# A change to a kernel

A Trainium2 kernel in raw Bass. Each change is traced through the code before it is run; then its result is given, and at the end why.

## The inputs

From the reference program:

~~~python
kernel_name = 'mk_gnn_resnorm_d2_gnn_r8_b397a4'
~~~

The reference program's inputs, by name, type and shape:

~~~text
x: float32 [2500, 256]
src: int32 [80000]
dst: int32 [80000]
edge_attr_64: float32 [80000, 64]
edge_type_8: int32 [80000]
L0_gnn_basis: float32 [4, 256, 256]
L0_gnn_comp: float32 [8, 4]
L0_gnn_loop_weight: float32 [256, 256]
L0_gnn_bias_param: float32 [256]
L1_gnn_W1: float32 [320, 256]
L1_gnn_b1: float32 [256]
L1_gnn_W2: float32 [256, 256]
L1_gnn_b2: float32 [256]
L1_gnn_Wg: float32 [320, 256]
L1_gnn_bg: float32 [256]
L1_gnn_gamma: float32 [256]
L1_gnn_beta: float32 [256]
~~~

## The kernel

This version passes the check below. Parts that the changes do not touch are left out, as marked.

~~~python
from contextlib import ExitStack
import concourse.bass as bass
from concourse import mybir
F32 = mybir.dt.float32
F32R = mybir.dt.float32r
I32 = mybir.dt.int32
ALU = mybir.AluOpType
ACT = mybir.ActivationFunctionType
AX = mybir.AxisListType
P = 128
GROUP = 5
RING0 = 5
PERIOD = 25
NODES_PER = 4
DRAIN0 = 12
BATCH = 4
WIN = 32
NODE_TILE = 125
EPS = 1e-5
def build(nc, x, xT, src, dst, etype, edge_T, basis, comp, loop_w, bias0,
          W1, b1, W2, b2, Wg, bg, gamma, beta, out):
    N, D = x.shape
    G = src.shape[0]
    TILES = G * GROUP
    DE = edge_T.shape[0]
    NB, NR = basis.shape[0], comp.shape[0]
    C = D // P
    NT = N // NODE_TILE
    PAIRS = G // 2
    NWIN = 2 * -(-N // (2 * WIN))
    NPAD = NWIN * WIN
    KB = C * NB
    BATCHES = NT // BATCH
    assert G % 2 == 1 and NT * NODE_TILE == N and NT % BATCH == 0 and 2 * DE == P and KB == 8
    assert G == NT // NODES_PER * PERIOD and PERIOD == RING0 * (NODES_PER + 1)
    GE = GROUP * P
    h_table = nc.dram_tensor("node_table", [N, 2 * D], F32, kind="Internal").ap()
    x1_dram = nc.dram_tensor("x1_rows", [N, D], F32, kind="Internal").ap()
    xb_dram = nc.dram_tensor("x1_beta_rows", [N, D], F32, kind="Internal").ap()
    ctx = ExitStack()
    with ctx:
        def sb(name, shape, dt=F32):
            return ctx.enter_context(nc.sbuf_tensor(name, shape, dt))
        def sem(name):
            return ctx.enter_context(nc.semaphore(name))
        bank = [ctx.enter_context(nc.psum_tensor(f"bank{i}", [P, 512], F32)) for i in range(8)]
        ident = sb("ident", [P, P])
# ... lines 48 to 60 left out
        basis_sb = sb("basis_sb", [P, KB, D])
        loop_sb = sb("loop_sb", [P, C, D])
        comp_bc = sb("comp_bc", [P, NR * NB])
        comp_T = sb("comp_T", [P, NB, NR])
        bias0_row = sb("bias0_row", [1, D])
        ones_f = sb("ones_f", [1, P])
# ... lines 67 to 76 left out
        gamma_bc = sb("gamma_bc", [P, D])
        beta_bc = sb("beta_bc", [P, D])
        sumT1 = sb("sumT1", [P, C, NPAD])
        hot_r = sb("hot_r", [P, 2, GROUP, WIN], F32R)
        xT_s = sb("xT_s", [P, C, NODE_TILE])
# ... lines 82 to 87 left out
        eps = sb("eps", [P, 1])
        ctx0 = ExitStack()
        with ctx0:
            def sb0(name, shape, dt=F32):
                return ctx0.enter_context(nc.sbuf_tensor(name, shape, dt))
# ... lines 93 to 100 left out
            with ExitStack() as ctx_i:
                iota_i = ctx_i.enter_context(nc.sbuf_tensor("iota_i", [P, NPAD], I32))
                dst_i = ctx_i.enter_context(nc.sbuf_tensor("dst_i", [P, TILES], I32))
                typ_i = ctx_i.enter_context(nc.sbuf_tensor("typ_i", [P, TILES], I32))
# ... lines 105 to 116 left out
        f_x = sb("f_x", [P, NT, D])
        f_xb = sb("f_xb", [P, NT, D])
        f_sum = sb("f_sum", [P, 2, C, BATCH * NODE_TILE])
        rows = sb("rows", [P, 2 * GROUP, 2 * D])
        f_stats = sb("f_stats", [P, BATCH, 6])
        f_mv = sb("f_mv", [P, 2, NT, 2])
        f_std = sb("f_std", [P, 2, NT, 1])
        f_rstd = sb("f_rstd", [P, 2, NT, 1])
        f_shift = sb("f_shift", [P, 2, NT, 1])
        ident_set, iota_set, consts = sem("ident_set"), sem("iota_set"), sem("consts")
        edges_in, weights_in, b2_in = sem("edges_in"), sem("weights_in"), sem("b2_in")
# ... lines 128 to 141 left out
        xT_in = sem("xT_in")
        staged, mixed, stats_ready, var_ready, std_ready, rstd_ready = (
            sem("staged"), sem("mixed"), sem("stats_ready"), sem("var_ready"), sem("std_ready"), sem("rstd_ready"))
        x1_ready, x1_turned, x1T_ready = sem("x1_ready"), sem("x1_turned"), sem("x1T_ready")
# ... lines 146 to 151 left out
        z_ready, pre_ready, gate_ready, turned = (
            sem("z_ready"), sem("pre_ready"), sem("gate_ready"), sem("turned"))
# ... lines 154 to 156 left out
        hot1_ready, sum1_ready, sum1_kept, sum1_turned, sum1_added, layer1_summed = (
            sem("hot1_ready"), sem("sum1_ready"), sem("sum1_kept"), sem("sum1_turned"), sem("sum1_added"),
            sem("layer1_summed"))
        x1_in, xb_in = sem("x1_in"), sem("xb_in")
        sum_staged, sum_turned, fy_ready, fz_ready, fr_ready = (
            sem(s) for s in ("sum_staged", "sum_turned", "fy_ready", "fz_ready", "fr_ready"))
        fstats_ready, fvar_ready, fstd_ready, frstd_ready, fshift_ready, fnorm_ready = (
            [sem(f"{s}{h}") for h in range(2)]
            for s in ("fstats_ready", "fvar_ready", "fstd_ready", "frstd_ready", "fshift_ready", "fnorm_ready"))
        passed = sem("passed")
        out_done = sem("out_done")
        def static(v):
            return isinstance(v, int)
# ... lines 170 to 177 left out
        def slot0(q):
            return (0, 1, 0, 1, 2)[q % RING0]
# ... lines 180 to 187 left out
        def group0_at(u, i):
            if static(i) and i >= G // PERIOD:
                return None
            return PERIOD * i + u, u % RING0
        def node0_at(u, i, lag):
            v = u - lag
            if v < 0:
                v, i = v + PERIOD, i - 1
            if v % RING0 or v == 0:
                return None
            n = NODES_PER * i + v // RING0 - 2
            return None if static(n) and not 0 <= n < NT else n
        def groups_before(n, i, m):
            return PERIOD * i + RING0 * (m + 2 + (m == NODES_PER - 1))
        def batches(first_lag, last_lag):
            return range(-first_lag, BATCHES + last_lag)
        def batch_at(time, lag):
            return time - lag if 0 <= time - lag < BATCHES else None
        def in_batch(b):
            return slice(BATCH * b, BATCH * (b + 1))
        def ticks(eng, tick):
            for i in range(2):
                for k in range(2 * GROUP):
                    tick(k, i)
            with eng.Fori(2, PAIRS) as i:
                for k in range(2 * GROUP):
                    tick(k, i)
            for k in range(3 * GROUP + 1):
                tick(k, PAIRS)
        def tile_at(k, i, lag):
            if static(i) and not 0 <= 2 * GROUP * i + k - lag < TILES:
                return None
            return 2 * GROUP * i + (k - lag), (k - lag) % (2 * GROUP), (k - lag) % GROUP, (k - lag) % 2
        def group_at(k, i, lag):
            at = tile_at(k, i, lag)
            if at is None or (k - lag) % GROUP:
                return None
            return 2 * i + (k - lag) // GROUP, ((k - lag) // GROUP) % 2
        def settle(eng):
            eng.sem_inc(passed, 1)
        def nodes(n):
            return bass.ds(n * NODE_TILE, NODE_TILE)
        block = ctx.enter_context(nc.Block())
        @block.sync
        def _(sp):
            sp.dma_start(dst_i[:, :], dst).then_inc(edges_in, 16)
            sp.dma_start(typ_i[:, :], etype).then_inc(edges_in, 16)
            sp.dma_start(comp_bc[:, :],
                         comp.rearrange("(o r) b -> o (r b)", o=1).to_broadcast([P, NR * NB])).then_inc(edges_in, 16)
            def load_src0(q, g, i):
                if not (static(g) and g < RING0):
                    sp.wait_ge(x_in[q], 16 * GROUP * i)
                sp.dma_start(src_slot[:, q, :], src[g, :, :]).then_inc(src0_in[q], 16)
            rounds(sp, RING0, load_src0)
            sp.wait_ge(layer0_summed, 1)
            sp.wait_ge(staged, NT)
            def load_edges(q, g, i):
                if not (static(g) and g < 2):
                    for j in range(GROUP):
                        sp.wait_ge(row_in[q * GROUP + j], 16 * i)
                sp.dma_start(src_slot[:, q, :], src[g, :, :]).then_inc(src1_in[q], 16)
                if not (static(g) and g < 2):
                    sp.wait_ge(edge_split, 2 * (g - 1))
                for half in range(2):
                    sp.dma_start(edge_f[half * DE:(half + 1) * DE, q, :],
                                 edge_T[:, bass.ds(g * GE, GE)]).then_inc(edge_in[q], 16)
            def by_tile(rows_dram):
                return rows_dram.rearrange("(n p) d -> p n d", p=NODE_TILE)
            third = PAIRS // 3
            for q in range(2):
                load_edges(q, q, 0)
            for at in range(3):
                with sp.Fori(max(1, at * third), PAIRS if at == 2 else (at + 1) * third) as i:
                    for q in range(2):
                        load_edges(q, 2 * i + q, i)
                if at == 0:
                    sp.wait_ge(x1_out, 16 * NT)
                    sp.dma_start(f_x[0:NODE_TILE, :, :], by_tile(x1_dram)).then_inc(x1_in, 16)
                if at == 1:
                    sp.wait_ge(xb_out, 16 * NT)
                    sp.dma_start(f_xb[0:NODE_TILE, :, :], by_tile(xb_dram)).then_inc(xb_in, 16)
            load_edges(0, G - 1, PAIRS)
            for b in range(BATCHES):
                sp.wait_ge(fnorm_ready[1], BATCH * (b + 1))
                sp.dma_start(by_tile(out)[:, in_batch(b), :], f_x[0:NODE_TILE, in_batch(b), :]).then_inc(out_done, 16)
            sp.wait_ge(out_done, 16 * BATCHES)
        @block.gpsimd
        def _(pool):
            pool.memset(ident[:, :], 0.0).then_inc(pool_zeroed, 1)
            pool.iota(iota_i[:, :], [[1, NPAD]], base=0, channel_multiplier=0).then_inc(iota_set, 1)
            pool.wait_ge(pool_zeroed, 1)
            pool.affine_select(out=ident[:, :], in_=ident[:, :], compare_op=ALU.not_equal, fill=1.0,
                               base=0, pattern=[[-1, P]], channel_multiplier=1).then_inc(ident_set, 1)
            def gather_x(q, g, i):
                pool.wait_ge(src0_in[q], 16 * (i + 1))
                if not (static(g) and g < RING0):
                    pool.wait_ge(x_used, g - (RING0 - 1))
                    settle(pool)
                for j in range(GROUP):
                    pool.indirect_dma_start(
                        out=x_rows[:, q * GROUP + j, :], out_offset=None, in_=x,
                        in_offset=bass.IndirectOffsetOnAxis(ap=src_slot[:, q, j:j + 1], axis=0)).then_inc(x_in[q], 16)
            rounds(pool, RING0, gather_x)
            pool.wait_ge(table_out, 16 * NT)
            pool.wait_ge(x1_out, 16 * NT)
            pool.wait_ge(xb_out, 16 * NT)
            def gather_row(k, i, lag):
                t, ten, five, _ = tile_at(k, i, lag)
                if at := group_at(k, i, lag):
                    pool.wait_ge(src1_in[at[1]], 16 * (i + (k - lag) // (2 * GROUP) + 1))
                    settle(pool)
                if not (static(t) and t < 2 * GROUP):
                    pool.wait_ge(msg_ready, t - (2 * GROUP - 1))
                    settle(pool)
                pool.indirect_dma_start(
                    out=rows[:, ten, :], out_offset=None, in_=h_table,
                    in_offset=bass.IndirectOffsetOnAxis(ap=src_slot[:, ten // GROUP, five:five + 1], axis=0)
                ).then_inc(row_in[ten], 16)
            def tick(k, i):
                if tile_at(k, i, -GROUP):
                    gather_row(k, i, -GROUP)
                at = tile_at(k, i, 6)
                if at and at[2] % 2 == 0:
                    t, ten, five, _ = at
                    pool.wait_ge(msg_hi_ready, t + 1)
                    pool.tensor_tensor(msg_lo[:, ten, :], msg[:, five, :], msg_hi[:, ten, :].bitcast(F32),
                                       ALU.subtract).then_inc(lo_by_pool, 1)
            for t in range(GROUP):
                gather_row(t, 0, 0)
            ticks(pool, tick)
            pool.wait_ge(weights_in, 16 * 16)
            for b in range(BATCHES):
                pool.wait_ge(fnorm_ready[0], BATCH * (b + 1))
                normed = f_x[0:NODE_TILE, in_batch(b), :]
                pool.tensor_tensor(
                    normed, normed,
                    gamma_bc[0:NODE_TILE, :].rearrange("p (o d) -> p o d", o=1).to_broadcast([NODE_TILE, BATCH, D]),
                    ALU.mult).then_inc(fz_ready, 1)
        @block.scalar
        def _(act):
            def row(v, n):
                return v.rearrange("(o n) -> o n", o=1).to_broadcast([P, n])
            act.wait_ge(consts, 5)
            for k in range(2, KB):
                act.activation(sumT0[:, k, :], zero[:, 0:1].to_broadcast([P, NPAD]), ACT.Copy).then_inc(sums_zero, 1)
            b2_row = b2.rearrange("(o n) -> o n", o=1)
            for to, at in [
# ... lines 335 to 350 left out
            ]:
                act.dma_start(to, at).then_inc(weights_in, 16)
            act.dma_start(b2_two[32:33, :], b2_row).then_inc(b2_in, 16)
            for c in range(C):
                act.activation(sumT1[:, c, :], zero[:, 0:1].to_broadcast([P, NPAD]), ACT.Copy).then_inc(sums_zero, 1)
            act.wait_ge(plan_ready, 2)
            widest = act.value_load(span_i[0:1, 0:1], min_val=0, max_val=N)
            T = NODE_TILE
            def begin(n):
                if not (static(n) and n == 0):
                    act.wait_ge(mixed, n)
                act.dma_start(xT_s[:, :, :], xT[:, :, nodes(n)]).then_inc(xT_in, 16)
                act.activation(stage[:, :, :], sumT0[:, :, nodes(n)], ACT.Copy).then_inc(staged, 1)
            def dense(n):
                act.wait_ge(var_ready, n + 1)
                act.activation(std[0:T, :], mv[0:T, 1:2], ACT.Sqrt, bias=eps[0:T, 0:1]).then_inc(std_ready, 1)
                act.wait_ge(x1_ready, n + 1)
                act.dma_start(x1_dram[nodes(n), :], x1_s[0:T, :]).then_inc(x1_out, 16)
                act.wait_ge(x1_turned, n + 1)
                if not (static(n) and n == 0):
                    act.wait_ge(table_mm, n)
                act.activation(x1T[:, :, :].rearrange("p c n -> p (c n)"), bank[1][:, 0:C * T],
                               ACT.Copy).then_inc(x1T_ready, 1)
            def store_table(n):
                act.wait_ge(xb_ready, n + 1)
                act.dma_start(xb_dram[nodes(n), :], xb_s[0:T, :]).then_inc(xb_out, 16)
                act.wait_ge(table_ready, n + 1)
                act.dma_start(h_table[nodes(n), :], table_s[0:T, :]).then_inc(table_out, 16)
            with act.If(widest < WIN):
                def tile(n, i, m):
                    dense(n)
                    if not (static(n) and n == NT - 1):
                        i, m = (i, m + 1) if m < NODES_PER - 1 else (i + 1, 0)
                        before = groups_before(n + 1, i, m)
                        act.wait_ge(sum0_added, min(before, G) if static(before) else before)
                        begin(n + 1)
                    store_table(n)
                act.wait_ge(sum0_added, groups_before(0, 0, 0))
                begin(0)
                for m in range(NODES_PER):
# ... lines 391 to 396 left out
            with act.Else():
                act.wait_ge(layer0_summed, 1)
                begin(0)
                dense(0)
                store_table(0)
                with act.Fori(1, NT) as n:
                    begin(n)
                    dense(n)
                    store_table(n)
            def split_hi(g, q, i):
                act.wait_ge(edge_in[q], 32 * (i + 1))
                if not (static(g) and g < 2):
                    act.wait_ge(z_ready, GROUP * (g - 1))
                act.activation(edge_r[:, q, :], edge_f[:, q, :], ACT.Copy).then_inc(edge_hi, 1)
            split_hi(0, 0, 0)
            split_hi(1, 1, 0)
            def layer1(windows):
                def keep(s):
                    act.wait_ge(sum1_ready, s + 1)
                    if not (static(s) and s == 0):
                        act.wait_ge(sum1_turned, s)
                    act.activation(sum_rows[:, :], bank[6][0:WIN, 0:D], ACT.Copy).then_inc(sum1_kept, 1)
                def tick(k, i):
                    at = group_at(k, i, -GROUP)
                    if at and not (static(at[0]) and at[0] < 2):
                        split_hi(*at, i + (k + GROUP) // (2 * GROUP))
                    if at := tile_at(k, i, 1):
                        t, ten, _, _ = at
                        act.wait_ge(pre_ready, t + 1)
                        act.activation(rows[:, ten, D:2 * D], rows[:, ten, D:2 * D], ACT.Sigmoid).then_inc(gate_ready, 1)
                    if at := tile_at(k, i, 5):
                        t, ten, five, _ = at
                        if (at := group_at(k, i, 5)) and not (static(at[0]) and at[0] < 2):
                            act.wait_ge(sum1_ready, (at[0] - 1) * windows)
                        act.wait_ge(msg_ready, t + 1)
                        act.activation(msg_hi[:, ten, :], msg[:, five, :], ACT.Copy).then_inc(msg_hi_ready, 1)
                    if at := tile_at(k, i, 1):
                        t, _, five, two = at
                        act.wait_ge(turned, t + 1)
                        if not (static(t) and t < GROUP):
                            act.wait_ge(core_ready, t - (GROUP - 1))
                        act.activation(h_hi[:, five, :], bank[2 + two][:, 0:D], ACT.Relu).then_inc(hi_ready, 1)
                    if windows == 1:
                        if at := group_at(k, i, 11):
                            keep(at[0])
                    elif at := group_at(k, i, 11):
                        g, q = at
                        settle(act)
                        if static(g) and g == 0:
                            keep(0)
                        with act.Fori(1 if static(g) and g == 0 else 0, windows) as w:
                            keep(g * windows + w)
                ticks(act, tick)
            with act.If(widest < WIN):
                layer1(1)
            with act.Else():
                layer1(NWIN)
            act.wait_ge(layer1_summed, 1)
            def deviation(h, b):
                act.wait_ge(fvar_ready[h], BATCH * (b + 1))
                act.activation(f_std[0:T, h, in_batch(b), :], f_mv[0:T, h, in_batch(b), 1:2], ACT.Sqrt,
                               bias=eps[0:T, 0:1]).then_inc(fstd_ready[h], 1)
            def norm(h, b):
                act.wait_ge(fshift_ready[h], b + 1)
                for n in range(BATCH * b, BATCH * (b + 1)):
                    act.activation(f_x[0:T, n, :], f_x[0:T, n, :], ACT.Identity, scale=f_rstd[0:T, h, n, :],
                                   bias=f_shift[0:T, h, n, :]).then_inc(fnorm_ready[h], 1)
            for time in batches(1, 3):
                if (b := batch_at(time, -1)) is not None:
                    if b >= 2:
                        act.wait_ge(sum_turned, b - 1)
                    act.activation(f_sum[:, b % 2, :, :], sumT1[:, :, b * BATCH * T:(b + 1) * BATCH * T],
                                   ACT.Copy).then_inc(sum_staged, 1)
                if (b := batch_at(time, 0)) is not None:
                    deviation(0, b)
                if (b := batch_at(time, 3)) is not None:
                    norm(1, b)
                if (b := batch_at(time, 2)) is not None:
                    deviation(1, b)
                if (b := batch_at(time, 0)) is not None:
                    norm(0, b)
        @block.tensor
        def _(pe):
            pe.wait_ge(ident_set, 1)
            pe.wait_ge(ext_ready, 2)
            for s in range(2):
                pe.transpose(bank[s][0:G, 0:P], ext[:, s, 0:G], ident[:, :]).then_inc(ext_turned, 1)
            pe.wait_ge(wide_ready, 2)
            for s in range(2):
                pe.matmul(bank[2 + s][:, 0:G], ext_wide[0:G, s, :], ident[0:G, 0:G]).then_inc(plan_wide, 1)
            pe.wait_ge(plan_ready, 2)
            widest = pe.value_load(span_i[0:1, 0:1], min_val=0, max_val=N)
            T = NODE_TILE
            def mix(n, half):
                if half == 0:
                    pe.wait_ge(staged, n + 1)
                    if static(n) and n == 0:
                        pe.wait_ge(weights_in, 16 * 16)
                    else:
                        pe.wait_ge(x1_ready, n)
                to = bank[0][0:T, 0:D]
                for k in range(half * KB // 2, (half + 1) * KB // 2):
                    pe.matmul(to, stage[:, k, :], basis_sb[:, k, :], start=(k == 0), stop=False)
                if half == 1:
                    pe.wait_ge(xT_in, 16 * (n + 1))
                    pe.matmul(to, ones_f[0:1, 0:T], bias0_row[0:1, :], start=False, stop=False)
                    for c in range(C):
                        pe.matmul(bank[0][0:T, c * P:(c + 1) * P], xT_s[:, c, :], ident[:, :],
                                  start=False, stop=False, skip_group_check=True)
                    for c in range(C):
                        last = pe.matmul(to, xT_s[:, c, :], loop_sb[:, c, :], start=False, stop=(c == C - 1))
                    last.then_inc(mixed, 1)
            def turn_x1(n):
                pe.wait_ge(x1_ready, n + 1)
                if not (static(n) and n == 0):
                    pe.wait_ge(x1T_ready, n)
                for c in range(C):
                    last = pe.transpose(bank[1][:, c * T:(c + 1) * T], x1_s[0:T, c * P:(c + 1) * P], ident[0:T, 0:T])
                last.then_inc(x1_turned, 1)
            def table(n):
                pe.wait_ge(x1T_ready, n + 1)
                if not (static(n) and n == 0):
                    pe.wait_ge(table_ready, n)
                for c in range(C):
                    last = pe.matmul(bank[2][0:T, :], x1T[:, c, :], wx[:, c, :], start=(c == 0), stop=(c == C - 1))
                last.then_inc(table_mm, 1)
            def layer0(windows):
                def step(q, slot, s, first):
                    pe.wait_ge(whot_ready, s + 1)
                    if not first:
# ... lines 527 to 549 left out
                def time(u, i):
                    if at := group0_at(u, i):
                        group(at[1], at[0], PERIOD // RING0 * i + u // RING0)
                    for lag, work in ((1, lambda n: mix(n, 0)), (2, lambda n: mix(n, 1)), (4, turn_x1), (5, table)):
                        if (n := node0_at(u, i, lag)) is not None:
                            work(n)
                def whole(n):
                    mix(n, 0)
                    mix(n, 1)
                    turn_x1(n)
                    table(n)
                if windows == 1:
# ... lines 562 to 569 left out
            with pe.Else():
                layer0(NWIN)
            pe.wait_ge(split_w, 6)
            def layer1(windows):
                def sum_tile(q, slot, j):
                    for part in (msg_hi, msg_lo):
                        last = pe.matmul(bank[6][0:WIN, 0:D], hot_r[:, slot, j, :], part[:, q * GROUP + j, :],
                                         start=(j == 0 and part is msg_hi),
                                         stop=(j == GROUP - 1 and part is msg_lo))
                    if j == GROUP - 1:
                        last.then_inc(sum1_ready, 1)
                def begin(s):
                    pe.wait_ge(hot1_ready, s + 1)
                    if not (static(s) and s == 0):
                        pe.wait_ge(sum1_kept, s)
# ... lines 585 to 588 left out
                def turn(s):
                    pe.wait_ge(sum1_kept, s + 1)
                    if not (static(s) and s == 0):
                        pe.wait_ge(sum1_added, s)
                    settle(pe)
                    for c in range(C):
                        last = pe.transpose(bank[7][:, c * WIN:(c + 1) * WIN], sum_rows[:, c * P:(c + 1) * P],
                                            ident[0:WIN, 0:WIN])
                    last.then_inc(sum1_turned, 1)
# ... lines 598 to 655 left out
                                turn(g * windows + 2 * w + v)
                    if windows == 1 and (at := group_at(k, i, 13)):
                        turn(at[0])
                edge_products(0, 0, 0)
                ticks(pe, tick)
            with pe.If(widest < WIN):
                layer1(1)
            with pe.Else():
                layer1(NWIN)
            for b in range(BATCHES):
                pe.wait_ge(sum_staged, b + 1)
                if b >= 2:
                    pe.wait_ge(fy_ready, 2 * (b - 1))
                for q in range(BATCH):
                    for c in range(C):
                        last = pe.transpose(bank[2 + 2 * (b % 2) + q // 2][0:T, q % 2 * D + c * P:q % 2 * D + (c + 1) * P],
                                            f_sum[:, b % 2, c, q * T:(q + 1) * T], ident[:, :])
                last.then_inc(sum_turned, 1)
        @block.vector
        def _(dve):
            dve.memset(zero[:, :], 0.0).then_inc(consts, 1)
            dve.memset(b2_two[:, :], 0.0).then_inc(consts, 1)
            dve.memset(ones_r[:, :].bitcast(F32), 1.0).then_inc(consts, 1)
            dve.memset(eps[:, :], EPS).then_inc(consts, 1)
            dve.memset(ones_f[:, :], 1.0).then_inc(consts, 1)
            for k in range(2):
                dve.memset(sumT0[:, k, :], 0.0).then_inc(sums_zero, 1)
            dve.wait_ge(edges_in, 48)
            dve.tensor_copy(dst_f[:, :], dst_i[:, :]).then_inc(floats_ready, 1)
# ... lines 685 to 768 left out
                def add(slot, s, base):
                    dve.wait_ge(sum0_ready, s + 1)
                    if not (static(s) and s == 0):
                        dve.wait_ge(sum0_added, s)
                    to = sumT0[:, :, bass.ds(base, WIN)]
                    dve.tensor_tensor(to, to, bank[5 + slot][:, 0:KB * WIN].rearrange("p (k w) -> p k w", k=KB),
                                      ALU.add).then_inc(sum0_added, 1)
# ... lines 776 to 811 left out
                    def whole(n):
                        variance0(n)
                        norm0(n)
                        add_beta(n)
                        table(n)
# ... lines 817 to 835 left out
            T = NODE_TILE
# ... lines 837 to 851 left out
            def add_beta(n):
                if not (static(n) and n == 0):
                    dve.wait_ge(xb_out, 16 * n)
                dve.wait_ge(x1_ready, n + 1)
                dve.tensor_tensor(xb_s[0:T, :], x1_s[0:T, :], beta_bc[0:T, :], ALU.add).then_inc(xb_ready, 1)
            def table(n):
                dve.wait_ge(table_mm, n + 1)
                if not (static(n) and n == 0):
                    dve.wait_ge(table_out, 16 * n)
                dve.tensor_tensor(table_s[0:T, :], bank[2][0:T, :], bx_bc[0:T, :], ALU.add).then_inc(table_ready, 1)
            with dve.If(widest < WIN):
                layer0(1)
            with dve.Else():
                layer0(NWIN)
            dve.wait_ge(sums_zero, KB + C)
            def split_lo(g, q, half):
                dve.wait_ge(edge_hi, g + 1)
                at = slice(half * GE // 2, (half + 1) * GE // 2)
                dve.tensor_tensor(edge_r[DE:P, q, at], edge_f[DE:P, q, at], edge_r[DE:P, q, at].bitcast(F32),
                                  ALU.subtract).then_inc(edge_split, 1)
            def layer1(windows):
                split_lo(0, 0, 0)
                split_lo(0, 0, 1)
                def hot1(slot, g, s, window, first):
                    if not first:
                        dve.wait_ge(sum1_ready, s - 1)
                    make_hot(hot_r[:, slot, :, :], g, window, hot1_ready)
                def add(s, base):
                    dve.wait_ge(sum1_turned, s + 1)
                    if not (static(s) and s == 0):
                        dve.wait_ge(sum1_added, s)
                    to = sumT1[:, :, bass.ds(base, WIN)]
                    dve.tensor_tensor(to, to, bank[7][:, 0:C * WIN].rearrange("p (c w) -> p c w", c=C),
                                      ALU.add).then_inc(sum1_added, 1)
                def tick(k, i):
                    for half, ahead in ((0, 4), (1, 2)):
# ... lines 888 to 937 left out
                                s = g * windows + 2 * w + v
                                hot1(v, g, s, 2 * w + v, False)
                                add(s, (2 * w + v) * WIN)
                ticks(dve, tick)
                dve.wait_ge(sum1_added, G * windows)
                dve.sem_inc(layer1_summed, 1)
            with dve.If(widest < WIN):
                layer1(1)
            with dve.Else():
                layer1(NWIN)
            def variance(h, b):
                for q in range(BATCH):
                    dve.bn_stats(f_stats[0:T, q, :], f_x[0:T, BATCH * b + q, :]).then_inc(fstats_ready[h], 1)
                for q in range(BATCH):
                    n = BATCH * b + q
                    dve.wait_ge(fstats_ready[h], n + 1)
                    dve.bn_aggr(f_mv[0:T, h, n, :], f_stats[0:T, q, :]).then_inc(fvar_ready[h], 1)
            def scale_and_shift(h, b):
                batch = in_batch(b)
                dve.wait_ge(fstd_ready[h], b + 1)
                dve.reciprocal(f_rstd[0:T, h, batch, :], f_std[0:T, h, batch, :]).then_inc(frstd_ready[h], 1)
                dve.wait_ge(frstd_ready[h], b + 1)
                dve.scalar_tensor_tensor(out=f_shift[0:T, h, batch, :], in0=f_mv[0:T, h, batch, 0:1], scalar=-1.0,
                                         in1=f_rstd[0:T, h, batch, :], op0=ALU.mult,
                                         op1=ALU.mult).then_inc(fshift_ready[h], 1)
            dve.wait_ge(x1_in, 16)
            dve.wait_ge(xb_in, 16)
            for time in batches(0, 3):
                if (b := batch_at(time, 0)) is not None:
                    dve.wait_ge(sum_turned, b + 1)
                    for half in range(2):
                        first = BATCH * b + 2 * half
                        two = f_x[0:T, first:first + 2, :].rearrange("p n d -> p (n d)")
                        dve.tensor_tensor(two, bank[2 + 2 * (b % 2) + half][0:T, :], two, ALU.add).then_inc(fy_ready, 1)
                    dve.wait_ge(fy_ready, 2 * (b + 1))
                    variance(0, b)
                if (b := batch_at(time, 3)) is not None:
                    scale_and_shift(1, b)
                if (b := batch_at(time, 2)) is not None:
                    dve.wait_ge(fz_ready, b + 1)
                    scaled = f_x[0:T, in_batch(b), :]
                    dve.tensor_tensor(scaled, scaled, f_xb[0:T, in_batch(b), :], ALU.add).then_inc(fr_ready, 1)
                    dve.wait_ge(fr_ready, b + 1)
                    variance(1, b)
                if (b := batch_at(time, 0)) is not None:
                    scale_and_shift(0, b)
def kernel(x, src, dst, edge_attr_64, edge_type_8, L0_gnn_basis, L0_gnn_comp, L0_gnn_loop_weight,
           L0_gnn_bias_param, L1_gnn_W1, L1_gnn_b1, L1_gnn_W2, L1_gnn_b2, L1_gnn_Wg, L1_gnn_bg,
# ... lines 986 to 990 left out
    N, D = x.shape
    E = np.asarray(src).shape[0]
    tiles = E // P
    def laid(a):
        return np.ascontiguousarray(np.asarray(a))
# ... lines 996 to 1008 left out
    args = {name: nc.dram_tensor(f"in_{name}", a.shape, mybir.dt.from_np(a.dtype), kind="ExternalInput").ap()
            for name, a in arrays.items()}
    out = nc.dram_tensor("out_rows", [N, D], F32, kind="ExternalOutput").ap()
# ... lines 1012 to 1015 left out
~~~

## The check

Each version is built for the chip and then run in the instruction-level simulator with its race detector on. The run must end, and the outputs must be finite and agree with the reference within bounds. A version can fail by a data race, a semaphore race, a deadlock, NaN or inf, wrong values, a read of memory that it has not written, or a refusal by the build. The simulator fills memory that was never written with NaN and refuses most reads of bytes that still belong to an earlier tile. The race detector takes semaphore waits and drains, with what follows from them, as order. Queue order serves between TensorE's matmuls and transposes, except in the row-tile case below; on another engine it does not order a compute instruction's write after an earlier compute instruction's read, whatever the distance. It also counts as data races, when nothing orders them, two engines on one PSUM bank and 32-partition quadrant, reads included; two matmuls from different row tiles of one tiling mode into one bank and quadrant; and two Pool instructions in which different Q7 cores both read or both write the same 16 partitions, the cores being counted from each operand's start partition. A wait on an engine's compute instruction covers its earlier compute instructions. Most reads of SBUF or PSUM bytes last written under another tensor's name are refused, padding included.

## Change 1, to the kernel above

~~~diff
--- before.py
+++ after.py
@@ -32,7 +32,7 @@
     KB = C * NB
     BATCHES = NT // BATCH
     assert G % 2 == 1 and NT * NODE_TILE == N and NT % BATCH == 0 and 2 * DE == P and KB == 8
-    assert G == NT // NODES_PER * PERIOD and PERIOD == RING0 * (NODES_PER + 1)
+    assert G == NT // NODES_PER * PERIOD and BATCH == NODES_PER and PERIOD == RING0 * (NODES_PER + 1)
     GE = GROUP * P
     h_table = nc.dram_tensor("node_table", [N, 2 * D], F32, kind="Internal").ap()
     x1_dram = nc.dram_tensor("x1_rows", [N, D], F32, kind="Internal").ap()
@@ -158,11 +158,12 @@
             sem("hot1_ready"), sem("sum1_ready"), sem("sum1_kept"), sem("sum1_turned"), sem("sum1_added"),
             sem("layer1_summed"))
         x1_in, xb_in = sem("x1_in"), sem("xb_in")
-        sum_staged, sum_turned, fy_ready, fz_ready, fr_ready = (
-            sem(s) for s in ("sum_staged", "sum_turned", "fy_ready", "fz_ready", "fr_ready"))
-        fstats_ready, fvar_ready, fstd_ready, frstd_ready, fshift_ready, fnorm_ready = (
+        sum_staged, y_ready, fz_ready, fr_ready = (
+            sem(s) for s in ("sum_staged", "y_ready", "fz_ready", "fr_ready"))
+        fstats_ready, fvar_ready, fstd_ready, frstd_ready, fshift_ready = (
             [sem(f"{s}{h}") for h in range(2)]
-            for s in ("fstats_ready", "fvar_ready", "fstd_ready", "frstd_ready", "fshift_ready", "fnorm_ready"))
+            for s in ("fstats_ready", "fvar_ready", "fstd_ready", "frstd_ready", "fshift_ready"))
+        normed, out_by_act, out_by_pool = sem("normed"), sem("out_by_act"), sem("out_by_pool")
         passed = sem("passed")
         out_done = sem("out_done")
         def static(v):
@@ -199,12 +200,14 @@
             return None if static(n) and not 0 <= n < NT else n
         def groups_before(n, i, m):
             return PERIOD * i + RING0 * (m + 2 + (m == NODES_PER - 1))
-        def batches(first_lag, last_lag):
-            return range(-first_lag, BATCHES + last_lag)
+        def batch_times(lag):
+            return range(BATCHES + lag)
         def batch_at(time, lag):
             return time - lag if 0 <= time - lag < BATCHES else None
         def in_batch(b):
             return slice(BATCH * b, BATCH * (b + 1))
+        def y_of(n):
+            return bank[n // 2 % 6][0:NODE_TILE, n % 2 * D:(n % 2 + 1) * D]
         def ticks(eng, tick):
             for i in range(2):
                 for k in range(2 * GROUP):
@@ -268,7 +271,8 @@
                     sp.dma_start(f_xb[0:NODE_TILE, :, :], by_tile(xb_dram)).then_inc(xb_in, 16)
             load_edges(0, G - 1, PAIRS)
             for b in range(BATCHES):
-                sp.wait_ge(fnorm_ready[1], BATCH * (b + 1))
+                sp.wait_ge(out_by_act, BATCH // 2 * (b + 1))
+                sp.wait_ge(out_by_pool, BATCH // 2 * (b + 1))
                 sp.dma_start(by_tile(out)[:, in_batch(b), :], f_x[0:NODE_TILE, in_batch(b), :]).then_inc(out_done, 16)
             sp.wait_ge(out_done, 16 * BATCHES)
         @block.gpsimd
@@ -316,13 +320,19 @@
                 gather_row(t, 0, 0)
             ticks(pool, tick)
             pool.wait_ge(weights_in, 16 * 16)
-            for b in range(BATCHES):
-                pool.wait_ge(fnorm_ready[0], BATCH * (b + 1))
-                normed = f_x[0:NODE_TILE, in_batch(b), :]
-                pool.tensor_tensor(
-                    normed, normed,
-                    gamma_bc[0:NODE_TILE, :].rearrange("p (o d) -> p o d", o=1).to_broadcast([NODE_TILE, BATCH, D]),
-                    ALU.mult).then_inc(fz_ready, 1)
+            T = NODE_TILE
+            for time in batch_times(3):
+                if (b := batch_at(time, 3)) is not None:
+                    pool.wait_ge(fshift_ready[1], b + 1)
+                    for n in range(BATCH * b + BATCH // 2, BATCH * (b + 1)):
+                        pool.tensor_scalar(f_x[0:T, n, :], f_x[0:T, n, :], f_rstd[0:T, 1, n, :], f_shift[0:T, 1, n, :],
+                                           ALU.mult, ALU.add).then_inc(out_by_pool, 1)
+                if (b := batch_at(time, 0)) is not None:
+                    pool.wait_ge(normed, BATCH * (b + 1))
+                    pool.tensor_tensor(
+                        f_x[0:T, in_batch(b), :], f_x[0:T, in_batch(b), :],
+                        gamma_bc[0:T, :].rearrange("p (o d) -> p o d", o=1).to_broadcast([T, BATCH, D]),
+                        ALU.mult).then_inc(fz_ready, 1)
         @block.scalar
         def _(act):
             def row(v, n):
@@ -359,9 +369,13 @@
             def begin(n):
                 if not (static(n) and n == 0):
                     act.wait_ge(mixed, n)
+                act.activation(stage[:, :, :], sumT0[:, :, nodes(n)], ACT.Copy).then_inc(staged, 1)
+            def load_xT(n):
                 act.dma_start(xT_s[:, :, :], xT[:, :, nodes(n)]).then_inc(xT_in, 16)
-                act.activation(stage[:, :, :], sumT0[:, :, nodes(n)], ACT.Copy).then_inc(staged, 1)
             def dense(n):
+                act.wait_ge(mixed, n + 1)
+                if not (static(n) and n == NT - 1):
+                    load_xT(n + 1)
                 act.wait_ge(var_ready, n + 1)
                 act.activation(std[0:T, :], mv[0:T, 1:2], ACT.Sqrt, bias=eps[0:T, 0:1]).then_inc(std_ready, 1)
                 act.wait_ge(x1_ready, n + 1)
@@ -376,6 +390,7 @@
                 act.dma_start(xb_dram[nodes(n), :], xb_s[0:T, :]).then_inc(xb_out, 16)
                 act.wait_ge(table_ready, n + 1)
                 act.dma_start(h_table[nodes(n), :], table_s[0:T, :]).then_inc(table_out, 16)
+            load_xT(0)
             with act.If(widest < WIN):
                 def tile(n, i, m):
                     dense(n)
@@ -399,10 +414,13 @@
                 begin(0)
                 dense(0)
                 store_table(0)
-                with act.Fori(1, NT) as n:
+                with act.Fori(1, NT - 1) as n:
                     begin(n)
                     dense(n)
                     store_table(n)
+                begin(NT - 1)
+                dense(NT - 1)
+                store_table(NT - 1)
             def split_hi(g, q, i):
                 act.wait_ge(edge_in[q], 32 * (i + 1))
                 if not (static(g) and g < 2):
@@ -410,6 +428,16 @@
                 act.activation(edge_r[:, q, :], edge_f[:, q, :], ACT.Copy).then_inc(edge_hi, 1)
             split_hi(0, 0, 0)
             split_hi(1, 1, 0)
+            def stage_batch(b):
+                act.activation(f_sum[:, b % 2, :, :], sumT1[:, :, b * BATCH * T:(b + 1) * BATCH * T],
+                               ACT.Copy).then_inc(sum_staged, 1)
+            def deviation(h, b):
+                act.wait_ge(fvar_ready[h], BATCH * (b + 1))
+                act.activation(f_std[0:T, h, in_batch(b), :], f_mv[0:T, h, in_batch(b), 1:2], ACT.Sqrt,
+                               bias=eps[0:T, 0:1]).then_inc(fstd_ready[h], 1)
+            def norm(h, n, of, ready):
+                act.activation(f_x[0:T, n, :], of, ACT.Identity, scale=f_rstd[0:T, h, n, :],
+                               bias=f_shift[0:T, h, n, :]).then_inc(ready, 1)
             def layer1(windows):
                 def keep(s):
                     act.wait_ge(sum1_ready, s + 1)
@@ -446,35 +474,41 @@
                             keep(0)
                         with act.Fori(1 if static(g) and g == 0 else 0, windows) as w:
                             keep(g * windows + w)
+                    if windows == 1 and static(i) and i == PAIRS:
+                        for b, when in ((0, 5), (1, 8)):
+                            if k == when:
+                                act.wait_ge(sum1_added, groups_before(BATCH * b + BATCH - 1, b, BATCH - 1))
+                                stage_batch(b)
+                        if k == 13:
+                            deviation(0, 0)
                 ticks(act, tick)
+                if windows > 1:
+                    act.wait_ge(layer1_summed, 1)
+                    stage_batch(0)
+                    stage_batch(1)
+                    deviation(0, 0)
             with act.If(widest < WIN):
                 layer1(1)
             with act.Else():
                 layer1(NWIN)
-            act.wait_ge(layer1_summed, 1)
-            def deviation(h, b):
-                act.wait_ge(fvar_ready[h], BATCH * (b + 1))
-                act.activation(f_std[0:T, h, in_batch(b), :], f_mv[0:T, h, in_batch(b), 1:2], ACT.Sqrt,
-                               bias=eps[0:T, 0:1]).then_inc(fstd_ready[h], 1)
-            def norm(h, b):
-                act.wait_ge(fshift_ready[h], b + 1)
-                for n in range(BATCH * b, BATCH * (b + 1)):
-                    act.activation(f_x[0:T, n, :], f_x[0:T, n, :], ACT.Identity, scale=f_rstd[0:T, h, n, :],
-                                   bias=f_shift[0:T, h, n, :]).then_inc(fnorm_ready[h], 1)
-            for time in batches(1, 3):
-                if (b := batch_at(time, -1)) is not None:
-                    if b >= 2:
-                        act.wait_ge(sum_turned, b - 1)
-                    act.activation(f_sum[:, b % 2, :, :], sumT1[:, :, b * BATCH * T:(b + 1) * BATCH * T],
-                                   ACT.Copy).then_inc(sum_staged, 1)
-                if (b := batch_at(time, 0)) is not None:
+            for time in batch_times(3):
+                if (b := batch_at(time, -1)) is not None and b >= 2:
+                    if b == 2:
+                        act.wait_ge(layer1_summed, 1)
+                    act.wait_ge(y_ready, BATCH * (b - 1))
+                    stage_batch(b)
+                if (b := batch_at(time, 0)) is not None and b >= 1:
                     deviation(0, b)
                 if (b := batch_at(time, 3)) is not None:
-                    norm(1, b)
+                    act.wait_ge(fshift_ready[1], b + 1)
+                    for n in range(BATCH * b, BATCH * b + BATCH // 2):
+                        norm(1, n, f_x[0:T, n, :], out_by_act)
                 if (b := batch_at(time, 2)) is not None:
                     deviation(1, b)
                 if (b := batch_at(time, 0)) is not None:
-                    norm(0, b)
+                    act.wait_ge(fshift_ready[0], b + 1)
+                    for n in range(BATCH * b, BATCH * (b + 1)):
+                        norm(0, n, y_of(n), normed)
         @block.tensor
         def _(pe):
             pe.wait_ge(ident_set, 1)
@@ -487,24 +521,25 @@
             pe.wait_ge(plan_ready, 2)
             widest = pe.value_load(span_i[0:1, 0:1], min_val=0, max_val=N)
             T = NODE_TILE
-            def mix(n, half):
+            def mix_x(n):
+                pe.wait_ge(xT_in, 16 * (n + 1))
+                if static(n) and n == 0:
+                    pe.wait_ge(weights_in, 16 * 16)
+                else:
+                    pe.wait_ge(x1_ready, n)
+                pe.matmul(bank[0][0:T, 0:D], ones_f[0:1, 0:T], bias0_row[0:1, :], start=True, stop=False)
+                for c in range(C):
+                    pe.matmul(bank[0][0:T, c * P:(c + 1) * P], xT_s[:, c, :], ident[:, :],
+                              start=False, stop=False, skip_group_check=True)
+                for c in range(C):
+                    pe.matmul(bank[0][0:T, 0:D], xT_s[:, c, :], loop_sb[:, c, :], start=False, stop=False)
+            def mix_sums(n, half):
                 if half == 0:
                     pe.wait_ge(staged, n + 1)
-                    if static(n) and n == 0:
-                        pe.wait_ge(weights_in, 16 * 16)
-                    else:
-                        pe.wait_ge(x1_ready, n)
-                to = bank[0][0:T, 0:D]
                 for k in range(half * KB // 2, (half + 1) * KB // 2):
-                    pe.matmul(to, stage[:, k, :], basis_sb[:, k, :], start=(k == 0), stop=False)
+                    last = pe.matmul(bank[0][0:T, 0:D], stage[:, k, :], basis_sb[:, k, :], start=False,
+                                     stop=(k == KB - 1))
                 if half == 1:
-                    pe.wait_ge(xT_in, 16 * (n + 1))
-                    pe.matmul(to, ones_f[0:1, 0:T], bias0_row[0:1, :], start=False, stop=False)
-                    for c in range(C):
-                        pe.matmul(bank[0][0:T, c * P:(c + 1) * P], xT_s[:, c, :], ident[:, :],
-                                  start=False, stop=False, skip_group_check=True)
-                    for c in range(C):
-                        last = pe.matmul(to, xT_s[:, c, :], loop_sb[:, c, :], start=False, stop=(c == C - 1))
                     last.then_inc(mixed, 1)
             def turn_x1(n):
                 pe.wait_ge(x1_ready, n + 1)
@@ -550,12 +585,14 @@
                 def time(u, i):
                     if at := group0_at(u, i):
                         group(at[1], at[0], PERIOD // RING0 * i + u // RING0)
-                    for lag, work in ((1, lambda n: mix(n, 0)), (2, lambda n: mix(n, 1)), (4, turn_x1), (5, table)):
+                    for lag, work in ((0, mix_x), (1, lambda n: mix_sums(n, 0)),
+                                      (2, lambda n: mix_sums(n, 1)), (4, turn_x1), (5, table)):
                         if (n := node0_at(u, i, lag)) is not None:
                             work(n)
                 def whole(n):
-                    mix(n, 0)
-                    mix(n, 1)
+                    mix_x(n)
+                    mix_sums(n, 0)
+                    mix_sums(n, 1)
                     turn_x1(n)
                     table(n)
                 if windows == 1:
@@ -570,6 +607,13 @@
             with pe.Else():
                 layer0(NWIN)
             pe.wait_ge(split_w, 6)
+            def sums_and_x1(n):
+                for c in range(C):
+                    to = y_of(n)[:, c * P:(c + 1) * P]
+                    pe.matmul(to, ident[0:T, 0:T], f_x[0:T, n, c * P:(c + 1) * P], start=True, stop=False)
+                    last = pe.matmul(to, f_sum[:, n // BATCH % 2, c, n % BATCH * T:(n % BATCH + 1) * T], ident[:, :],
+                                     start=False, stop=True)
+                last.then_inc(y_ready, 1)
             def layer1(windows):
                 def sum_tile(q, slot, j):
                     for part in (msg_hi, msg_lo):
@@ -656,21 +700,30 @@
                                 turn(g * windows + 2 * w + v)
                     if windows == 1 and (at := group_at(k, i, 13)):
                         turn(at[0])
+                    if windows == 1 and static(i) and i == PAIRS and 8 <= k < 8 + BATCH:
+                        if k == 8:
+                            pe.wait_ge(sum_staged, 1)
+                            pe.wait_ge(x1_in, 16)
+                            pe.wait_ge(pre_ready, TILES)
+                        sums_and_x1(k - 8)
                 edge_products(0, 0, 0)
                 ticks(pe, tick)
+                if windows > 1:
+                    pe.wait_ge(sum_staged, 1)
+                    pe.wait_ge(x1_in, 16)
+                    pe.wait_ge(pre_ready, TILES)
+                    for n in range(BATCH):
+                        sums_and_x1(n)
             with pe.If(widest < WIN):
                 layer1(1)
             with pe.Else():
                 layer1(NWIN)
-            for b in range(BATCHES):
+            for b in range(1, BATCHES):
                 pe.wait_ge(sum_staged, b + 1)
-                if b >= 2:
-                    pe.wait_ge(fy_ready, 2 * (b - 1))
-                for q in range(BATCH):
-                    for c in range(C):
-                        last = pe.transpose(bank[2 + 2 * (b % 2) + q // 2][0:T, q % 2 * D + c * P:q % 2 * D + (c + 1) * P],
-                                            f_sum[:, b % 2, c, q * T:(q + 1) * T], ident[:, :])
-                last.then_inc(sum_turned, 1)
+                if b >= 3:
+                    pe.wait_ge(normed, BATCH * (b - 2))
+                for n in range(BATCH * b, BATCH * (b + 1)):
+                    sums_and_x1(n)
         @block.vector
         def _(dve):
             dve.memset(zero[:, :], 0.0).then_inc(consts, 1)
@@ -869,6 +922,22 @@
                 at = slice(half * GE // 2, (half + 1) * GE // 2)
                 dve.tensor_tensor(edge_r[DE:P, q, at], edge_f[DE:P, q, at], edge_r[DE:P, q, at].bitcast(F32),
                                   ALU.subtract).then_inc(edge_split, 1)
+            def variance(h, b):
+                for n in range(BATCH * b, BATCH * (b + 1)):
+                    if h == 0:
+                        dve.wait_ge(y_ready, n + 1)
+                    dve.bn_stats(f_stats[0:T, n % BATCH, :], f_x[0:T, n, :] if h else y_of(n)).then_inc(fstats_ready[h], 1)
+                for n in range(BATCH * b, BATCH * (b + 1)):
+                    dve.wait_ge(fstats_ready[h], n + 1)
+                    dve.bn_aggr(f_mv[0:T, h, n, :], f_stats[0:T, n % BATCH, :]).then_inc(fvar_ready[h], 1)
+            def scale_and_shift(h, b):
+                batch = in_batch(b)
+                dve.wait_ge(fstd_ready[h], b + 1)
+                dve.reciprocal(f_rstd[0:T, h, batch, :], f_std[0:T, h, batch, :]).then_inc(frstd_ready[h], 1)
+                dve.wait_ge(frstd_ready[h], b + 1)
+                dve.scalar_tensor_tensor(out=f_shift[0:T, h, batch, :], in0=f_mv[0:T, h, batch, 0:1], scalar=-1.0,
+                                         in1=f_rstd[0:T, h, batch, :], op0=ALU.mult,
+                                         op1=ALU.mult).then_inc(fshift_ready[h], 1)
             def layer1(windows):
                 split_lo(0, 0, 0)
                 split_lo(0, 0, 1)
@@ -938,38 +1007,24 @@
                                 s = g * windows + 2 * w + v
                                 hot1(v, g, s, 2 * w + v, False)
                                 add(s, (2 * w + v) * WIN)
+                    if windows == 1 and static(i) and i == PAIRS:
+                        if k == 12:
+                            variance(0, 0)
+                        if k == 14:
+                            scale_and_shift(0, 0)
                 ticks(dve, tick)
                 dve.wait_ge(sum1_added, G * windows)
                 dve.sem_inc(layer1_summed, 1)
+                if windows > 1:
+                    variance(0, 0)
+                    scale_and_shift(0, 0)
             with dve.If(widest < WIN):
                 layer1(1)
             with dve.Else():
                 layer1(NWIN)
-            def variance(h, b):
-                for q in range(BATCH):
-                    dve.bn_stats(f_stats[0:T, q, :], f_x[0:T, BATCH * b + q, :]).then_inc(fstats_ready[h], 1)
-                for q in range(BATCH):
-                    n = BATCH * b + q
-                    dve.wait_ge(fstats_ready[h], n + 1)
-                    dve.bn_aggr(f_mv[0:T, h, n, :], f_stats[0:T, q, :]).then_inc(fvar_ready[h], 1)
-            def scale_and_shift(h, b):
-                batch = in_batch(b)
-                dve.wait_ge(fstd_ready[h], b + 1)
-                dve.reciprocal(f_rstd[0:T, h, batch, :], f_std[0:T, h, batch, :]).then_inc(frstd_ready[h], 1)
-                dve.wait_ge(frstd_ready[h], b + 1)
-                dve.scalar_tensor_tensor(out=f_shift[0:T, h, batch, :], in0=f_mv[0:T, h, batch, 0:1], scalar=-1.0,
-                                         in1=f_rstd[0:T, h, batch, :], op0=ALU.mult,
-                                         op1=ALU.mult).then_inc(fshift_ready[h], 1)
-            dve.wait_ge(x1_in, 16)
             dve.wait_ge(xb_in, 16)
-            for time in batches(0, 3):
-                if (b := batch_at(time, 0)) is not None:
-                    dve.wait_ge(sum_turned, b + 1)
-                    for half in range(2):
-                        first = BATCH * b + 2 * half
-                        two = f_x[0:T, first:first + 2, :].rearrange("p n d -> p (n d)")
-                        dve.tensor_tensor(two, bank[2 + 2 * (b % 2) + half][0:T, :], two, ALU.add).then_inc(fy_ready, 1)
-                    dve.wait_ge(fy_ready, 2 * (b + 1))
+            for time in batch_times(3):
+                if (b := batch_at(time, 0)) is not None and b >= 1:
                     variance(0, b)
                 if (b := batch_at(time, 3)) is not None:
                     scale_and_shift(1, b)
@@ -979,7 +1034,7 @@
                     dve.tensor_tensor(scaled, scaled, f_xb[0:T, in_batch(b), :], ALU.add).then_inc(fr_ready, 1)
                     dve.wait_ge(fr_ready, b + 1)
                     variance(1, b)
-                if (b := batch_at(time, 0)) is not None:
+                if (b := batch_at(time, 0)) is not None and b >= 1:
                     scale_and_shift(0, b)
 def kernel(x, src, dst, edge_attr_64, edge_type_8, L0_gnn_basis, L0_gnn_comp, L0_gnn_loop_weight,
            L0_gnn_bias_param, L1_gnn_W1, L1_gnn_b1, L1_gnn_W2, L1_gnn_b2, L1_gnn_Wg, L1_gnn_bg,
~~~

### Trace

1. The diff, hunk by hunk.
- The assert adds `BATCH == NODES_PER`.
- Semaphores: `sum_turned`, `fy_ready` and `fnorm_ready` go. `y_ready`, `normed`, `out_by_act` and `out_by_pool` come.
- `batches` becomes `batch_times`. `y_of(n)` names a half of `bank[n // 2 % 6]`.
- SP's output loop waits on the two out counters.
- Pool: half of the last norm by `tensor_scalar`; the gamma multiply is kept.
- ACT: `xT_s` is loaded by `load_xT`. The last `Fori` trip is peeled. `stage_batch` and `deviation(0, 0)` move into the layer 1 tail. `norm(0, ...)` reads PSUM.
- PE: `mix` splits into `mix_x` and `mix_sums` on bank 0. `sums_and_x1` adds x1 to the sums in PSUM, with batch 0 inside the tail ticks.
- DVE: `variance(0, b)` reads `y_of(n)`. The add of PSUM into `f_x` is gone. Batch 0 moves into the tail.

2. Layer 0 order: can `mix_x` deadlock or meet old `xT_s`? `node0_at` at lag 0 gives n = 4i-1 at u=5, 4i at u=10, 4i+1 at u=15 and 4i+2 at u=20. So `mix_x(0)` runs at u=10, i=0 and `mix_sums(0, 0)` at u=11.
- `mix_x(n)` waits `xT_in` >= 16(n+1). `load_xT(0)` comes before the If, and `load_xT(n+1)` sits in `dense(n)` behind `act.wait_ge(mixed, n + 1)`.
- `mixed` is on the last matmul of node n. TensorE matmuls complete in program order, as the Trainium skill's TensorE page states, so the reads of `xT_s` are finished.
- `mix_x(n)` waits `x1_ready` >= n before it restarts bank 0. That count needs node n-1's mix, which is earlier on PE.
- The peeled last trip makes `n == NT - 1` static, so no load past the end is issued. No cycle appears in the printed lines; the bodies of layer0 and variance0 are partly left out.

3. Bank 0 accumulation: `start=True` stands on the bias matmul over all D columns, and everything later has `start=False` until k = KB-1. A group-0 step between the halves would matter only if it wrote bank 0; the printed add reads `bank[5 + slot]`, slots 0 to 2. `step` is left out in part.

4. Tail order for batch 0. At i = PAIRS, ACT k=5 waits `sum1_added` >= `groups_before(3, 0, 3)` = 5*(3+2+1) = 30; at k=8 it waits 25+30 = 55. G = 25 * BATCHES and G is odd, so BATCHES is odd; with three or more, G >= 75 and both counts are reached by groups well before the last.
- PE k=8 waits `sum_staged` >= 1, DVE k=12 waits `y_ready` up to 4, ACT k=13 waits `fvar_ready[0]` >= 4, and DVE k=14 waits `fstd_ready[0]` >= 1. Each wait looks to an earlier tick.
- ACT's last group's `keep` is at k=11, before that deviation. The chain does not close on itself.

5. `f_sum` reuse: `stage_batch(2)` at time 1 overwrites slot 0 behind `y_ready` >= 4, which follows all of batch 0's matmuls. `stage_batch(3)` waits 8. Slot order is held by `act.wait_ge(y_ready, BATCH * (b - 1))`.

6. Bank reuse across batches: batch 0 has banks 0 and 1, batch 1 banks 2 and 3, batch 2 banks 4 and 5, batch 3 banks 0 and 1 again. PE waits `normed` >= 4(b-2) for b >= 3, that is 4 for b=3. ACT's norm waited `fshift_ready[0]`, which follows DVE's statistics, so both readers of the old contents are finished. The question between batches is closed.

7. Within a batch: does any order stand between PE's write of an odd node and DVE's read of the even node beside it? `y_of(n)` is `bank[n // 2 % 6]`, columns `n % 2 * D` onward. With a `[P, 512]` bank and two halves, nodes 4 and 5 are both in bank 2, partitions 0 to 124, hence the same four quadrants.
- PE, b=1: `for n in range(BATCH * b, BATCH * (b + 1)): sums_and_x1(n)`. After the waits in front of the loop (`sum_staged` >= 2) none stands between nodes. Node 4 ends with `last.then_inc(y_ready, 1)`, making 5; node 5's four matmuls into bank 2 follow at once.
- DVE, `variance(0, 1)`: `dve.wait_ge(y_ready, n + 1)` with n=4 waits for 5, then `dve.bn_stats(..., y_of(n))` reads bank 2's first half.
- So the read of node 4 may start at value 5, when node 5's matmuls (value 6) are being issued into the same bank. The columns differ; the Trainium skill's PSUM page says that a PE write and a VectorE read of one bank and quadrant collide at disjoint columns too.

8. Might another wait order that pair? DVE's waits before node 4's statistics are `sum1_added`, `xb_in`, and those of `scale_and_shift(0, 0)`; none implies `y_ready` >= 6. PE before node 5 waits `sum_staged` >= 2 only, and nothing there follows DVE's read of node 4. In the other direction, `normed` guards batches three apart. Hence the pair is unordered both ways.
- The removed code had `last.then_inc(sum_turned, 1)` once per batch, after all of its writes, and `dve.wait_ge(sum_turned, b + 1)`, so the per-node `y_ready` is what opens the gap.
- Batch 0 has the same shape: nodes 0 and 1 share bank 0, and DVE at k=12 waits `y_ready` >= 1. Whether an earlier tick wait orders PE's k=9 there depends on omitted tick lines, but batch 1 does not depend on them.
- The pattern repeats for each later even node, such as 6 and 7 in bank 3.

9. Remaining places, briefly.
- Sharing of `f_stats` between halves: after `variance(0, b)` DVE waits `fr_ready` or `frstd_ready`, whose increments come from later DVE instructions and so cover `bn_aggr`.
- SP's out DMA waits two ACT and two Pool increments per batch, `BATCH // 2 * (b + 1)` each, both single-producer counts.
- Pool's `tensor_scalar` takes SBUF operands only, with `[T, 1]` scalars, and starts behind `fshift_ready[1]`.
- Pool at time 3 waits `fshift_ready[1]` >= 1 before gamma of batch 3. DVE's time 3 needs batch 3's y, gated by `normed` >= 4 from ACT time 0, so no cycle arises.
- Both matmuls of `sums_and_x1` open and close a group per column half in sequence, so the second `start=True` clears only bits of finished sums.

10. Weighing: semaphore counts, buffer reuse and the wait chain hold where printed. The one fault found is PE writing node 5 (and 7, and later odd nodes) while DVE's `bn_stats` reads the even node in the same bank and quadrants, with nothing ordering them. It rests wholly on printed lines and on every schedule the pair is unordered. The forecast is a data race in the form of a PSUM bank conflict.

Verdict before the run: it fails with a data race (chance of passing: 5 in 100).

### Result

The version failed with a data race.

~~~text
PsumBankConflict: PSUM bank conflict (core 0): DVE READ(bank0) and the earlier PE WRITE(bank0) both use PSUM bank 0, partitions 0-31, and nothing orders them: the earlier instruction is PE instruction #9971 and engine DVE is only synchronized with PE instructions through #9965.
Prior Instruction I-4601 :  PE Matmult out=[dt.float32@bank0_set+384:[[512, 125], [1, 128]]] in=[dt.float32@ident_set:[[128, 128], [1, 128]], dt.float32@f_sum_set+625:[[2000, 128], [1, 125]]] start_tensor_calc=False stop_tensor_calc=True tile_size=(128, 128) tile_position=(0, 0)  update:S[y_ready]++1
Current Instruction I-8943 : DVE BNStats wait:S[y_ready]>=1 out=[dt.float32@f_stats_set:[[24, 125], [1, 6]]] in=[dt.float32@bank0_set:[[512, 125], [1, 256]]]  update:S[fstats_ready0]++1
~~~

## Trying a fix

Steps 7 and 8 found this fault; the message shows the batch 0 instance: DVE's `y_ready`>=1 covers PE through #9965, while node 1's final matmul, #9971, writes `bank0`. Every even node's wait must count its odd neighbour; mending it in `variance` covers all batches.

~~~diff
--- before.py
+++ after.py
@@ -926,5 +926,5 @@
                 for n in range(BATCH * b, BATCH * (b + 1)):
                     if h == 0:
-                        dve.wait_ge(y_ready, n + 1)
+                        dve.wait_ge(y_ready, n // 2 * 2 + 2)
                     dve.bn_stats(f_stats[0:T, n % BATCH, :], f_x[0:T, n, :] if h else y_of(n)).then_inc(fstats_ready[h], 1)
                 for n in range(BATCH * b, BATCH * (b + 1)):
~~~

Nodes 0 and 1 now both wait for 2, nodes 2 and 3 for 4, so both writers of a bank finish before either read. The largest count per batch stays 4(b+1), which PE reaches without waiting for that batch's statistics, so no new cycle arises. PE reuses a bank three batches later, behind `normed`. The remaining risk is a second fault in the moved tail, where some lines are left out. Chance of passing: 85 in 100.

The patched version passed the check.

The pass confirms that waiting for both nodes of a bank orders the reported pair and those like it; the patched version was not run on a chip. The patch cures the fault. It gives up the overlap of an even node's `bn_stats` with the odd neighbour's matmuls in that bank, which is the overlap that is illegal. Incrementing `y_ready` once per pair would also serve, but the other `y_ready` counts would change too.

## Why change 1 failed

The task's check and the Trainium skill's PSUM page give the rule: two engines are kept apart by bank and 32-partition quadrant, not by address. Before the change `sum_turned` was incremented once per batch, behind every write, so DVE's one wait on it covered both halves of each bank.

On a chip an overlap raises `PSUM_COLLISION` and returns mostly wrong data. Batch 1 and later, where PE goes straight from the even node to the odd one, make an overlap likely (not run).

The trace in hindsight. Steps 7 and 8 decided it: the shared bank and the per-node wait are the real cause. Step 8 has one false list: "DVE's waits before node 4's statistics are `sum1_added`, `xb_in`, and those of `scale_and_shift(0, 0)`" leaves out the waits of `variance(0, 0)`, which include `y_ready` up to 4; that is still below the 6 needed, so the conclusion stands.

Step 8 left batch 0 open because tick lines are left out. The result settles it: no earlier wait ordered that pair, and batch 0 is the pair met first. Step 2 (layer0, variance0), step 3 (`step`) and step 4 (the tick bodies) also rested partly on left-out lines; the patched version's pass leaves them without a reported fault.

To carry over. When a per-batch semaphore becomes a per-item one and two items share a PSUM bank, check that each access another engine makes to that bank and 32-partition quadrant is ordered before the read or after it, whichever columns it touches. Here the odd node's write is put before the read by the reader's wait, and the write three batches later is put after it by `normed`.
